# A change to a kernel

A Trainium2 kernel in raw Bass. Each change is traced through the code before it is run; then its result is given, and at the end why.

## The inputs

From the reference program:

~~~python
kernel_name = 'mk_gnn_resnorm_d4_gnn_r64_809bf7'
~~~

The reference program's inputs, by name, type and shape:

~~~text
x: float32 [100000, 64]
src: int32 [25000]
dst: int32 [25000]
edge_attr_32: float32 [25000, 32]
node_vec: float32 [100000]
L0_gnn_msg_w1: float32 [160, 64]
L0_gnn_msg_b1: float32 [64]
L0_gnn_msg_w2: float32 [64, 64]
L0_gnn_msg_b2: float32 [64]
L0_gnn_upd_w1: float32 [128, 64]
L0_gnn_upd_b1: float32 [64]
L0_gnn_upd_w2: float32 [64, 64]
L0_gnn_upd_b2: float32 [64]
L0_gnn_ln_g: float32 [64]
L0_gnn_ln_b: float32 [64]
L1_gnn_Wq: float32 [64, 64]
L1_gnn_bq: float32 [64]
L1_gnn_Wk: float32 [64, 64]
L1_gnn_bk: float32 [64]
L1_gnn_Wv: float32 [64, 64]
L1_gnn_bv: float32 [64]
L1_gnn_Wo: float32 [64, 64]
L1_gnn_bo: float32 [64]
L1_gnn_Wf: float32 [64, 64]
L1_gnn_bf: float32 [64]
L1_gnn_gamma: float32 [64]
L1_gnn_beta: float32 [64]
L3_gnn_W0: float32 [64, 64]
L3_gnn_b0: float32 [64]
L3_gnn_W1: float32 [64, 64]
L3_gnn_b1: float32 [64]
L3_gnn_W2: float32 [64, 64]
L3_gnn_b2: float32 [64]
~~~

## The kernel

This version passes the check below. Parts that the changes do not touch are left out, as marked.

~~~python
import concourse.bass as bass
from concourse import mybir
from contextlib import ExitStack
import itertools
F32 = mybir.dt.float32
I32 = mybir.dt.int32
ALU = mybir.AluOpType
ACT = mybir.ActivationFunctionType
AX = mybir.AxisListType
N = 100000
E = 25000
H = 64
# ... lines 13 to 15 left out
EPS = 1e-5
P = 128
# ... lines 18 to 26 left out
STEPS = 50
TILES = STEPS * CT
CW = CT * P
ROWS = STEPS * CW
NP = 125
NPP = N // NP
G = NPP // STEPS
DW = G * H
QN = 4
QW = (G // QN) * NP
def steps(eng, peeled=2):
    for it in range(peeled):
        yield it, it % 2, it // 2
    with eng.Fori(0, (STEPS - peeled) // 2) as i:
        yield i * 2 + peeled, 0, i + peeled // 2
        yield i * 2 + (peeled + 1), 1, i + peeled // 2
def wake(eng, sem, value, woke):
    eng.wait_ge(sem, value)
    eng.sem_inc(woke, 1)
class Chain:
    def __init__(self, eng, sem, links=0):
        self.eng, self.sem, self.links, self.step, self.n = eng, sem, links, 0, 0
    def start(self, step):
        assert self.n in (0, self.links), (self.n, self.links)
        self.step, self.n = step, 0
    def __call__(self, ins):
        self.n += 1
        ins.then_inc(self.sem, 1)
        self.eng.wait_ge(self.sem, self.step * self.links + self.n)
SCOPES = itertools.count()
def scope(nc, ctx):
    n = next(SCOPES)
    used = []
    def sem(name):
        used.append(nc.alloc_semaphore(f"{name}_{n}"))
        return used[-1]
# ... lines 63 to 67 left out
    sb = lambda name, shape, dt=F32: ctx.enter_context(nc.sbuf_tensor(f"{name}_{n}", shape, dt))
    ps = lambda name, shape: ctx.enter_context(nc.psum_tensor(f"{name}_{n}", shape, F32))
    return sb, ps, sem
def rows_of(table):
    return table.rearrange("(p n) h -> p (n h)", p=NP)
def halves(table):
    return table.rearrange("n (two h) -> (n two) h", two=2)
def over_tiles(col, width, n):
    return col.unsqueeze(2).to_broadcast([col.shape[0], n, width])
def over_rows(vec, parts, n):
    return vec[0:parts, :].unsqueeze(1).to_broadcast([parts, n, H])
def tiled(ap, n):
    return ap.rearrange("p (n h) -> p n h", n=n)
# ... lines 81 to 84 left out
def load_constants(nc, g):
    with ExitStack() as ctx:
        sb, ps, sem = scope(nc, ctx)
# ... lines 88 to 98 left out
        def _(sp):
            n = [0]
            def load(dst, src):
# ... lines 102 to 127 left out
def sort_edges(nc, g):
    with ExitStack() as ctx:
        sb, ps, sem = scope(nc, ctx)
# ... lines 131 to 151 left out
        s_dve, s_turn, s_turned, s_words = sem("dve_step"), sem("turn_ready"), sem("turned"), sem("words_stored")
        s_zero, s_next, s_same, s_keep = sem("zero_ready"), sem("next_loaded"), sem("same_ready"), sem("keep_stored")
        s_flt, s_cols, s_wr, s_out = sem("floats_ready"), sem("columns_turned"), sem("words_ready"), sem("columns_kept")
        w_pool = sem("pool_woke")
# ... lines 156 to 229 left out
        def _(pe):
            for n in range(2 * (LOGS - LOGW)):
                pe.wait_ge(s_turn, n + 1)
                src = bufs[TURNS[n]]
                for b in range(4):
                    last = pe.transpose(pT[:, b * P:(b + 1) * P], src[:, b * P:(b + 1) * P], ident[:, :])
                last.then_inc(s_turned, 1)
            pe.wait_ge(s_flt, 1)
            for n, (_, q, a) in enumerate(OUTS):
                for b in range(2):
                    last = pe.transpose(pU[n][:, b * P:(b + 1) * P], flt[:, q, a, b * P:(b + 1) * P], ident[:, :])
# ... lines 241 to 318 left out
def gather_pass(nc, g, table, width, index, keep_in, dt, fill=None):
    with ExitStack() as ctx:
        sb, ps, sem = scope(nc, ctx)
# ... lines 322 to 353 left out
def first(it, n):
    return isinstance(it, int) and it < n
def scatter_steps(pool, gather, scatter):
    for it, b, k in steps(pool, 4):
# ... lines 358 to 360 left out
    for it in (STEPS - 2, STEPS - 1):
        scatter(it, it % 2, it // 2)
def load_keep(sp, g, row, parts, keep, loaded, used, dma=None):
    for it, b, k in steps(sp):
# ... lines 365 to 369 left out
def messages(nc, g):
    with ExitStack() as ctx:
        sb, ps, sem = scope(nc, ctx)
# ... lines 373 to 378 left out
        hT = sb("hT", [H, CW])
# ... lines 380 to 382 left out
        rows = sb("sum_rows", [P, 2, CT, H])
# ... lines 384 to 391 left out
        ix_ready, turned, cat, eat, hid, act_h, msg, act_m = (sem(n) for n in (
# ... lines 393 to 395 left out
        w_pool, w_pe, w_dve = sem("pool_woke"), sem("pe_woke"), sem("dve_woke")
# ... lines 397 to 430 left out
        def _(pe):
            for it, b, k in steps(pe):
# ... lines 433 to 436 left out
                for t in range(CT):
                    last = pe.transpose(pE[:, t * P:(t + 1) * P], ea[:, b, t, :].bitcast(F32), g["ident"][:, :])
# ... lines 439 to 448 left out
                for t in range(CT):
                    last = pe.transpose(pB[:, t * H:(t + 1) * H], run[:, b, t * P:(t + 1) * P], g["ident"][0:H, 0:H])
                last.then_inc(back, 1)
        @block.scalar
        def _(act):
            for it, b, k in steps(act):
# ... lines 455 to 458 left out
                act.wait_ge(turned, it + 1)
                if not first(it, 1):
                    act.wait_ge(hid, it)
                act.activation(catT[:, :], pT[b][:, :], ACT.Copy).then_inc(cat, 1)
                act.wait_ge(hid, it + 1)
                if not first(it, 1):
                    act.wait_ge(msg, it)
                act.activation(hT[:, :], pH[:, :], ACT.Relu, bias=g["b_msg1"][:, 0:1]).then_inc(act_h, 1)
# ... lines 467 to 469 left out
                act.activation(mT[:, :], pM[:, :], ACT.Identity, bias=g["b_msg2"][:, 0:1]).then_inc(act_m, 1)
        @block.vector
        def _(dve):
            dve.tensor_scalar(g["src_x"][:, :], g["record"][:, :, ED], 2.0, None, ALU.mult)
            for it, b, k in steps(dve):
                if not first(it, 2):
                    wake(dve, turned, it - 1, w_dve)
                dve.tensor_copy(ea[:, b, :, :], g["record"][:, bass.ds(it * CT, CT), 0:ED]).then_inc(ea_ready, 1)
                wake(dve, got[b], (k + 1) * (16 * 2 * CT), w_dve)
                dve.tensor_copy(g["norm_src"][:, bass.ds(it * CT, CT)], ends[:, b, :, 0, H])
                dve.tensor_copy(g["norm_dst"][:, bass.ds(it * CT, CT)], ends[:, b, :, 1, H]).then_inc(norms, 1)
# ... lines 481 to 490 left out
                dve.tensor_tensor_scan(run[:, b, :], keep[:, b, :], mT[:, :],
                                       0.0 if first(it, 1) else run[:, 1 - b, CW - 1:CW], ALU.mult, ALU.add).then_inc(scanned, 1)
# ... lines 493 to 495 left out
                dve.tensor_copy(rows[:, b, :, :].rearrange("p t h -> p (t h)"), pB[:, :]).then_inc(rows_ready, 1)
def attention(nc, g):
    with ExitStack() as ctx:
        sb, ps, sem = scope(nc, ctx)
# ... lines 500 to 511 left out
        rows = sb("sum_rows", [P, 2, CT, H])
        pT = [ps("pT0", [P, CW]), ps("pT1", [P, CW])]
        pQ, pK, pV = ps("pQ", [H, CW]), ps("pK", [H, CW]), ps("pV", [H, CW])
        pS = ps("pS", [P, CW])
# ... lines 516 to 519 left out
        ix_ready, turned, cat, qkv, q_ready, prod_ready, score, clipped, exped, weighed = (sem(n) for n in (
            "index_staged", "ends_turned", "cat_copied", "qkv_ready", "q_biased", "prod_ready", "score_summed", "score_clipped",
            "exp_ready", "values_weighed"))
        scanned, back, rows_ready, s_dve = (sem(n) for n in ("scanned", "sums_turned_back", "sum_rows_ready", "dve_step"))
        w_pool, w_pe, w_dve = sem("pool_woke"), sem("pe_woke"), sem("dve_woke")
        block = ctx.enter_context(nc.Block())
        @block.gpsimd
        def _(pool):
# ... lines 528 to 531 left out
            def gather(it, b, k):
                if not first(it, 2):
                    wake(pool, turned, it - 1, w_pool)
                pool.tensor_copy(ix[:, 0, b, :], g["src_x"][:, bass.ds(it * CT, CT)]).then_inc(ix_ready, 1)
                pool.tensor_copy(ix[:, 1, b, :], g["dst_x"][:, bass.ds(it * CT, CT)]).then_inc(ix_ready, 1)
# ... lines 537 to 539 left out
            def scatter(it, b, k):
                if not first(it, 2):
                    wake(pool, sent[b], k * (16 * CT), w_pool)
                pool.tensor_copy(ix[:, 2, b, :], g["scat_dst_agg"][:, bass.ds(it * CT, CT)]).then_inc(ix_ready, 1)
# ... lines 544 to 547 left out
            for b in range(2):
                pool.wait_ge(sent[b], 16 * CT * STEPS // 2)
        @block.sync
        def _(sp):
            load_keep(sp, g, 0, P, keep, loaded, scanned)
            for b in range(2):
                sp.wait_ge(loaded[b], 16 * STEPS // 2)
        @block.tensor
        def _(pe):
            for it, b, k in steps(pe):
                wake(pe, got[b], (k + 1) * (16 * 2 * CT), w_pe)
                for t in range(CT):
                    last = pe.transpose(pT[b][:, t * P:(t + 1) * P], ends[:, b, t, :, :].rearrange("p e h -> p (e h)"), g["ident"][:, :])
                last.then_inc(turned, 1)
# ... lines 562 to 568 left out
                pe.matmul(pS[:, :], g["head_sum"][:, :], prod[:, :], start=True, stop=True).then_inc(score, 1)
# ... lines 570 to 572 left out
                for t in range(CT):
                    last = pe.transpose(pB[:, t * P:(t + 1) * P], run[:, b, t * P:(t + 1) * P], g["ident"][:, :])
                last.then_inc(back, 1)
        @block.scalar
        def _(act):
            for it, b, k in steps(act):
                act.wait_ge(turned, it + 1)
                if not first(it, 1):
                    act.wait_ge(qkv, it * 3)
                act.activation(catT[:, :], pT[b][:, :], ACT.Copy).then_inc(cat, 1)
# ... lines 583 to 585 left out
                act.activation(qT[:, :], pQ[:, :], ACT.Identity, bias=g["b_q"][:, 0:1]).then_inc(q_ready, 1)
# ... lines 587 to 592 left out
        def _(dve):
            link = Chain(dve, s_dve, 2)
            for it, b, k in steps(dve):
# ... lines 596 to 600 left out
                dve.scalar_tensor_tensor(prod[:, :], pK[:, :], g["b_k"][:, 0:1], qT[:, :], ALU.add, ALU.mult).then_inc(prod_ready, 1)
# ... lines 602 to 604 left out
                dve.tensor_scalar(clip[:, :], pS[:, :], 5.0, -5.0, ALU.min, ALU.max).then_inc(clipped, 1)
                wake(dve, exped, it + 1, w_dve)
                wake(dve, qkv, it * 3 + 3, w_dve)
                dve.scalar_tensor_tensor(mz[0:H, :], pV[:, :], g["b_v"][:, 0:1], e_low[:, :], ALU.add, ALU.mult).then_inc(weighed, 1)
# ... lines 609 to 614 left out
                dve.tensor_tensor_scan(run[:, b, :], keep[:, b, :], mz[:, :],
                                       0.0 if first(it, 1) else run[:, 1 - b, CW - 1:CW], ALU.mult, ALU.add).then_inc(scanned, 1)
# ... lines 617 to 622 left out
                dve.tensor_tensor(rows[:, b, :, :], sums[:, :, 0:H], rz[:, :, :], ALU.mult).then_inc(rows_ready, 1)
def spread(nc, g, table, index, keep_row, weight=None, bias=None, relu=False, scatter_to=None, scatter_ix=None, rows_to=None):
    with ExitStack() as ctx:
        sb, ps, sem = scope(nc, ctx)
# ... lines 627 to 635 left out
        rows = sb("sum_rows", [P, 2, CT, H])
# ... lines 637 to 642 left out
        ix_ready, turned, copied, prod, scaled_up = (sem(n) for n in ("index_staged", "rows_turned", "turned_copied", "product_ready", "rows_scaled"))
        scanned, back, rows_ready, s_dve = (sem(n) for n in ("scanned", "sums_turned_back", "sum_rows_ready", "dve_step"))
        w_pool, w_pe, w_dve = sem("pool_woke"), sem("pe_woke"), sem("dve_woke")
# ... lines 646 to 649 left out
        def _(pool):
            both = 2 if scatter_to is not None else 1
            def gather(it, b, k):
                if not first(it, 2):
                    wake(pool, scaled_up if weight is not None else turned, it - 1, w_pool)
                pool.tensor_copy(ix[:, 0, b, :], index[:, bass.ds(it * CT, CT)]).then_inc(ix_ready, 1)
                wake(pool, ix_ready, it * 2 - 1 if both == 2 and not first(it, 2) else it + 1, w_pool)
                gather_rows(pool, lambda t: got_rows[:, b, t, :], table, ix[:, 0], b, got[b])
            def scatter(it, b, k):
                if not first(it, 2):
                    wake(pool, sent[b], k * (16 * CT), w_pool)
                pool.tensor_copy(ix[:, 1, b, :], scatter_ix[:, bass.ds(it * CT, CT)]).then_inc(ix_ready, 1)
# ... lines 662 to 664 left out
            if scatter_to is not None:
                scatter_steps(pool, gather, scatter)
                for b in range(2):
                    pool.wait_ge(sent[b], per_row * STEPS // 2)
# ... lines 669 to 672 left out
        def _(sp):
            load_keep(sp, g, keep_row, H, keep, loaded, scanned)
            for b in range(2):
                sp.wait_ge(loaded[b], 16 * STEPS // 2)
        @block.tensor
        def _(pe):
            src = scaled if weight is not None else got_rows
            for it, b, k in steps(pe):
# ... lines 681 to 686 left out
                for t in range(CT):
                    last = pe.transpose(pT[b][:, t * P:(t + 1) * P], src[:, b, t, :], g["ident"][:, :])
                last.then_inc(turned, 1)
# ... lines 690 to 695 left out
                for t in range(CT):
                    last = pe.transpose(pB[:, t * H:(t + 1) * H], run[:, b, t * P:(t + 1) * P], g["ident"][0:H, 0:H])
                last.then_inc(back, 1)
        @block.scalar
        def _(act):
            if rows_to is not None:
                act.activation(lone[:, :], bias[0:1, :], ACT.Relu).then_inc(lone_ready, 1)
# ... lines 703 to 705 left out
            for it, b, k in steps(act):
                if weight is not None:
                    act.wait_ge(turned, it + 1)
# ... lines 709 to 711 left out
                if rows_to is not None:
                    act.wait_ge(rows_ready, it + 1)
                    act.dma_start(rows_to[bass.ds(it * CW, CW), :].rearrange("(p t) h -> p t h", t=CT),
                                  rows[:, b, :, :]).then_inc(sent[b], 16)
            if rows_to is not None:
                for b in range(2):
                    act.wait_ge(sent[b], per_row * STEPS // 2)
        @block.vector
        def _(dve):
            def scale(it, b, k):
                wake(dve, got[b], (k + 1) * (16 * CT), w_dve)
                if not first(it, 2):
                    wake(dve, turned, it - 1, w_dve)
                norm = g["norm_src"][:, bass.ds(it * CT, CT)]
                dve.tensor_tensor(scaled[:, b, :, :], got_rows[:, b, :, :], over_tiles(norm, H, CT), ALU.mult).then_inc(scaled_up, 1)
            link = Chain(dve, s_dve, 0 if weight is None else 2 if relu else 1)
            for it, b, k in steps(dve):
# ... lines 729 to 732 left out
                else:
                    wake(dve, turned, it + 1, w_dve)
# ... lines 735 to 739 left out
                dve.tensor_tensor_scan(run[:, b, :], keep[:, b, :], (pM if weight is not None else pT[b])[:, :],
                                       0.0 if first(it, 1) else run[:, 1 - b, CW - 1:CW], ALU.mult, ALU.add).then_inc(scanned, 1)
                wake(dve, back, it + 1, w_dve)
                sums = tiled(pB[:, :], CT)
                if weight is not None:
                    norm = g["norm_dst"][:, bass.ds(it * CT, CT)]
                    link(dve.tensor_tensor(normed[:, :, :], sums, over_tiles(norm, H, CT), ALU.mult))
                    if relu:
                        link(dve.tensor_tensor(biased[:, :, :], normed[:, :, :], over_rows(bias, P, CT), ALU.add))
                if not first(it, 2):
                    wake(dve, sent[b], k * per_row, w_dve)
                if weight is None:
                    dve.tensor_copy(rows[:, b, :, :], sums).then_inc(rows_ready, 1)
                elif relu:
                    dve.tensor_scalar(rows[:, b, :, :], biased[:, :, :], 0.0, None, ALU.max).then_inc(rows_ready, 1)
                else:
                    dve.tensor_tensor(rows[:, b, :, :], normed[:, :, :], over_rows(bias, P, CT), ALU.add).then_inc(rows_ready, 1)
def scatter_rows_of_nodes(nc, g):
    with ExitStack() as ctx:
        sb, ps, sem = scope(nc, ctx)
        ix = sb("ix", [P, 2, CT], I32)
        val = sb("val", [P, 2, CT], I32)
        staged, woke = sem("staged"), sem("pool_woke")
        sent = [sem("rows_sent_even"), sem("rows_sent_odd")]
        block = ctx.enter_context(nc.Block())
        @block.gpsimd
        def _(pool):
            for it, b, k in steps(pool):
                if not first(it, 2):
                    wake(pool, sent[b], k * (16 * CT), woke)
                pool.tensor_copy(val[:, b, :], g["slot_row"][:, bass.ds(it * CT, CT)])
                pool.tensor_copy(ix[:, b, :], g["scat_dst"][:, bass.ds(it * CT, CT)]).then_inc(staged, 1)
                wake(pool, staged, it + 1, woke)
                scatter_rows(pool, g["edge_row"], lambda t: val[:, b, t:t + 1], ix, b, sent[b])
            for b in range(2):
                pool.wait_ge(sent[b], 16 * CT * STEPS // 2)
def dense(nc, g, kind, x, agg, out):
    mlp, attend = kind == "mlp", kind == "attend"
    update = mlp or attend
    with ExitStack() as ctx:
# ... lines 780 to 849 stand in the diff
                    last.then_inc(turned, 1)
                def hidden(it, q):
                    wake(pe, cat, it * QN + (q + 1), w_pe)
# ... lines 853 to 876 stand in the diff
                    if mlp:
                        hidden(it, 0)
                        turn(it, b, 2)
                        hidden(it, 1)
                        project(it, b, 0)
                        turn(it, b, 3)
                        hidden(it, 2)
                        project(it, b, 1)
                        hidden(it, 3)
                    else:
                        project(it, b, 0)
                        turn(it, b, 2)
                        project(it, b, 1)
                        turn(it, b, 3)
                    project(it, b, 2)
                    project(it, b, 3)
        @block.scalar
        def _(act):
            def copy(it, q):
                act.wait_ge(turned, it * QN + (q + 1))
                if not (first(it, 1) and q < 2):
                    act.wait_ge(hid if mlp else outp, it * QN + (q - 1))
                act.activation(cT[q % 2][:, :], pT[q % 2][:, 0:QW], ACT.Copy).then_inc(cat, 1)
            def rectify(it, q):
                act.wait_ge(hid, it * QN + (q + 1))
# ... lines 902 to 916 stand in the diff
                        rectify(it, 0)
# ... lines 918 to 1074 stand in the diff
        sb, ps, sem = scope(nc, ctx)
        for name, shape in (("ident", [P, P]), ("w_msg1", [2 * H, H]), ("w_msg1e", [ED, H]), ("w_msg2", [H, H]),
                            ("w_upd1", [2 * H, H]), ("w_upd2", [H + 1, H]), ("w_out", [2 * H, H]), ("w_conv0", [H, H]),
                            ("w_conv1", [H, H]), ("w_conv2", [H, H]), ("wq", [P, H]), ("wk", [P, H]), ("wv", [P, H]),
                            ("head_sum", [H, P]), ("norm_src", [P, TILES]), ("norm_dst", [P, TILES])):
            g[name] = sb(name, shape)
        for name in ("b_msg1", "b_msg2", "b_upd1", "b_q", "b_k", "b_v"):
            g[name] = sb(name, [H, 1])
        for name in ("r_g", "r_b", "r_gamma", "r_beta", "r_bf", "r_bo", "r_c0", "r_c1", "r_c2"):
            g[name] = sb(name, [P, H])
        for name in ("edge_id", "scat_dst", "dst_id", "edge_id2", "scat_src", "slot_row", "scat_dst_agg", "dst_x", "src_x"):
            g[name] = sb(name, [P, TILES], I32)
        g["record"] = sb("record_of_slot", [P, TILES, ED + 1], I32)
        g["src_row"] = sb("src_row", [P, TILES, 1], I32)
        g["dst_id2"] = sb("dst_id2", [P, TILES, 1], I32)
        dram = lambda name, shape, dt=F32: nc.dram_tensor(name, shape, dt, kind="Internal").ap()
        g["words"] = dram("sort_words", (2, SLOTS + 8), I32)
        g["keep"] = dram("keep", (2, SLOTS + 8))
        g["records"] = dram("records", (E, ED + 1), I32)
        g["edge_row"] = dram("edge_row", (N, 1), I32)
        for name in ("A2", "A3", "X2", "X3"):
            g[name] = dram(name, (N, H))
        for name in ("XA0", "XA1"):
            g[name] = dram(name, (N, 2 * H))
        for name in ("H1", "H2"):
            g[name] = dram(name, (ROWS + 1, H))
        load_constants(nc, g)
        sort_edges(nc, g)
        gather_pass(nc, g, g["records"], ED + 1, g["edge_id"], g["record"], I32, fill=(("A2", None), ("A3", "r_c2")))
        messages(nc, g)
        dense(nc, g, "mlp", g["XA0"], None, g["XA1"])
        attention(nc, g)
        dense(nc, g, "attend", g["XA1"], None, g["X2"])
        gather_pass(nc, g, inputs["dst"], 1, g["edge_id2"], g["dst_id2"], I32)
        spread(nc, g, g["X2"], g["dst_id2"][:, :, 0], 1, scatter_to=g["A2"], scatter_ix=g["scat_src"])
        dense(nc, g, "add", g["X2"], g["A2"], g["X3"])
        scatter_rows_of_nodes(nc, g)
        gather_pass(nc, g, g["edge_row"], 1, g["record"][:, :, ED], g["src_row"], I32)
# ... lines 1113 to 1115 left out
        dense(nc, g, "add", g["X3"], g["A3"], out)
def kernel(**inputs):
    import numpy as np
    import concourse.bacc as bacc
    from concourse.bass_utils import run_bass_kernel_spmd as run
# ... lines 1121 to 1125 left out
    head_sum = (head[:, None] == head[None, :]) / float(np.sqrt(H))
    arrays = {n: np.asarray(a) for n, a in inputs.items()}
    for n in ("src", "dst"):
# ... lines 1129 to 1138 left out
~~~

## The check

Each version is built for the chip and then run in the instruction-level simulator with its race detector on. The run must end, and the outputs must be finite and agree with the reference within bounds. A version can fail by a data race, a semaphore race, a deadlock, NaN or inf, wrong values, a read of memory that it has not written, or a refusal by the build. The simulator fills memory that was never written with NaN and refuses most reads of bytes that still belong to an earlier tile. The race detector takes semaphore waits and drains, with what follows from them, as order. Queue order serves between TensorE's matmuls and transposes, except in the row-tile case below; on another engine it does not order a compute instruction's write after an earlier compute instruction's read, whatever the distance. It also counts as data races, when nothing orders them, two engines on one PSUM bank and 32-partition quadrant, reads included; two matmuls from different row tiles of one tiling mode into one bank and quadrant; and two Pool instructions in which different Q7 cores both read or both write the same 16 partitions, the cores being counted from each operand's start partition. A wait on an engine's compute instruction covers its earlier compute instructions. Most reads of SBUF or PSUM bytes last written under another tensor's name are refused, padding included.

## Change 1, to the kernel above

~~~diff
--- before.py
+++ after.py
@@ -780,70 +780,75 @@
         sb, ps, sem = scope(nc, ctx)
         xa = sb("xa", [NP, 2, G, 2 * H] if update else [NP, 2, 2, DW])
         z = sb("z", [NP, 2, DW])
-        sq = sb("sq", [NP, DW])
+        zsq = sb("zsq", [NP, DW])
         yw = 2 * H if mlp else H
         y = sb("y", [NP, 2, G, yw])
-        SUM, SQUARES, MEAN, VAR, RSTD = range(5)
-        st = sb("stats", [NP, 5, 2, G])
-        minus_half, s_half = sb("minus_half", [NP, 2, G]), sem("exponent_ready")
+        SUM, SQUARES, MEANSQ, VAR, NEGHALF, ROOT, SHIFTED, TMP, THREE_HALVES = range(9)
+        st = sb("stats", [NP, 9, 2, G])
+        which = slice(0, 2) if update else slice(1, 2)
+        MEAN, RSTD = 0, 1
+        pst = ps("pst", [NP, 2, 2, 128])
         load = [sem("loaded_even"), sem("loaded_odd")]
         store = [sem("stored_even"), sem("stored_odd")]
-        z_ready, zsq, y_ready, s_a, s_b, s_p, var_ready, rstd_ready = (sem(n) for n in (
-            "z_ready", "z_squared", "y_ready", "dve_step_h", "dve_step_z", "pool_step", "variance_ready", "rstd_ready"))
-        w_pe, w_pool, w_dve = sem("pe_woke"), sem("pool_woke"), sem("dve_woke")
+        z_ready, z_squared, z_used, y_ready, s_set, s_dve, s_pool, var_ready, root_ready = (sem(n) for n in (
+            "z_ready", "z_squared", "z_used", "y_ready", "constants_ready", "dve_step", "pool_step", "variance_ready", "root_ready"))
+        w_pe, w_pool, w_dve, w_sp = sem("pe_woke"), sem("pool_woke"), sem("dve_woke"), sem("sp_woke")
         if update:
-            h = sb("h", [NP, 2, DW])
             hsq = sb("hsq", [NP, DW])
             d = sb("d", [NP, 2, DW])
-            xb = sb("xb", [NP, DW])
+            xb = sb("xb", [NP, 2, DW])
             u = sb("u", [NP, DW])
-            xh = sb("xh", [NP, DW])
-            rb = sb("rb", [P, H])
             cT = [sb(f"cT{q}", [P, QW]) for q in range(2)]
             pT = [ps(f"pT{q}", [P, 512]) for q in range(2)]
-            turned, cat, outp, h_ready, hsqd, d_ready, xb_ready, s_rb = (sem(n) for n in (
-                "turned", "turned_copied", "rows_out", "h_ready", "h_squared", "d_ready", "biased_x_ready", "bias_ready"))
+            turned, cat, outp, hsqd, d_ready, xb_ready = (sem(n) for n in (
+                "turned", "turned_copied", "rows_out", "h_squared", "d_ready", "biased_x_ready"))
             if mlp:
+                h = sb("h", [NP, 2, DW])
                 hT = [sb(f"hT{q}", [H + 1, QW]) for q in range(2)]
                 pH = [ps(f"pH{q}", [H, 512]) for q in range(2)]
-                pO = [ps("pO", [NP, DW])]
-                pS = ps("pS", [NP, DW])
-                hid, act_h, silu, ones = sem("hidden_summed"), sem("hidden_ready"), sem("silu_ready"), sem("ones_ready")
+                pO = ps("pO", [NP, DW])
+                pS = ps("pS", [NP, DW // 2])
+                hid, act_h, silu, h_ready = sem("hidden_summed"), sem("hidden_ready"), sem("silu_ready"), sem("h_half_ready")
             else:
+                xh = sb("xh", [NP, 2, DW])
                 pO = [ps(f"pO{q}", [NP, DW]) for q in range(2)]
+                wc = sb("w_centred", [2 * H, H])
+                w_mean = sb("w_mean", [2 * H, 1])
+                bias = sb("bias_centred", [1, 8, H])
+                bias_mean = sb("bias_mean", [1, 1])
+                one = sb("one", [1, NP])
+                rstd = sb("rstd_h", [NP, G])
+                xh_ready = sem("xh_ready")
         block = ctx.enter_context(nc.Block())
         gq = G // QN
         LOADS = 16 if update else 32
+        def phases(eng):
+            yield from steps(eng, 4)
+            for it in (STEPS, STEPS + 1):
+                yield it, it % 2, it // 2
+        def tail(it):
+            return isinstance(it, int) and it >= STEPS
         @block.sync
         def _(sp):
-            def put(it, b, k):
-                sp.wait_ge(y_ready, it + 1)
-                sp.dma_start(rows_of(out)[:, bass.ds(it * (G * yw), G * yw)], y[:, b, :, :].rearrange("p n h -> p (n h)")).then_inc(store[b], 16)
             for it, b, k in steps(sp):
                 if not first(it, 2):
                     if update:
-                        sp.wait_ge(h_ready, it - 1)
-                        sp.wait_ge(xb_ready, it - 1)
+                        wake(sp, turned, (it - 1) * QN, w_sp)
+                        wake(sp, xb_ready, it - 1, w_sp)
+                        if mlp:
+                            wake(sp, h_ready, (it - 1) * 2, w_sp)
                     else:
-                        sp.wait_ge(z_ready, it - 1)
+                        wake(sp, z_ready, it - 1, w_sp)
                 if update:
                     sp.dma_start(xa[:, b, :, :].rearrange("p n h -> p (n h)"), rows_of(x)[:, bass.ds(it * (2 * DW), 2 * DW)]).then_inc(load[b], 16)
                 else:
                     sp.dma_start(xa[:, b, 0, :], rows_of(x)[:, bass.ds(it * DW, DW)]).then_inc(load[b], 16)
                     sp.dma_start(xa[:, b, 1, :], rows_of(agg)[:, bass.ds(it * DW, DW)]).then_inc(load[b], 16)
-                if not first(it, 2):
-                    put(it - 2, b, k - 1)
-            for it in (STEPS - 2, STEPS - 1):
-                put(it, it % 2, it // 2)
-            for b in range(2):
-                sp.wait_ge(store[b], 16 * STEPS // 2)
         if update:
             @block.tensor
             def _(pe):
                 def turn(it, b, q):
-                    if q < 2 and not first(it, 1):
-                        wake(pe, cat, it * QN + (q - 1), w_pe)
-                    elif q >= 2:
+                    if not (first(it, 1) and q < 2):
                         wake(pe, cat, it * QN + (q - 1), w_pe)
                     for j in range(gq):
                         last = pe.transpose(pT[q % 2][:, j * NP:(j + 1) * NP], xa[:, b, q * gq + j, :], g["ident"][0:NP, 0:NP])
@@ -853,24 +858,28 @@
                     if not (first(it, 1) and q < 2):
                         wake(pe, act_h, it * QN + (q - 1), w_pe)
                     pe.matmul(pH[q % 2][:, 0:QW], g["w_upd1"][:, :], cT[q % 2][:, :], start=True, stop=True).then_inc(hid, 1)
+                def biases(it, b):
+                    if not first(it, 2):
+                        wake(pe, xh_ready, it - 1, w_pe)
+                    for half in range(2):
+                        pe.matmul(pO[b][:, half * 512:(half + 1) * 512], one[:, :], bias[:, :, :].rearrange("p n h -> p (n h)"), start=True, stop=False)
                 def project(it, b, q):
                     if mlp:
                         wake(pe, act_h, it * QN + (q + 1), w_pe)
-                        if q == 0 and not first(it, 1):
-                            wake(pe, silu, it, w_pe)
-                        left, right, o = hT[q % 2], g["w_upd2"], pO[0]
+                        if q % 2 == 0 and not first(it, 1):
+                            wake(pe, silu, it * 2 + (q // 2 - 1), w_pe)
+                        left, right, o = hT[q % 2], g["w_upd2"], pO
                     else:
                         wake(pe, cat, it * QN + (q + 1), w_pe)
-                        if q == 0 and not first(it, 2):
-                            wake(pe, h_ready, it - 1, w_pe)
-                        left, right, o = cT[q % 2], g["w_out"], pO[b]
+                        left, right, o = cT[q % 2], wc, pO[b]
                     for j in range(gq):
                         c = (q * gq + j) * H
-                        last = pe.matmul(o[:, c:c + H], left[:, j * NP:(j + 1) * NP], right[:, :], start=True, stop=True)
+                        last = pe.matmul(o[:, c:c + H], left[:, j * NP:(j + 1) * NP], right[:, :], start=mlp, stop=True)
                     last.then_inc(outp, 1)
-                if mlp:
-                    pe.wait_ge(ones, 1)
+                pe.wait_ge(s_set, 1)
                 for it, b, k in steps(pe):
+                    if attend:
+                        biases(it, b)
                     wake(pe, load[b], (k + 1) * LOADS, w_pe)
                     turn(it, b, 0)
                     turn(it, b, 1)
@@ -902,15 +911,18 @@
                 if not (first(it, 1) and q < 2):
                     act.wait_ge(outp, it * QN + (q - 1))
                 act.activation(hT[q % 2][0:H, :], pH[q % 2][:, 0:QW], ACT.Relu, bias=g["b_upd1"][:, 0:1]).then_inc(act_h, 1)
-            def square_z(it, b):
-                act.wait_ge(z_ready, it + 1)
-                if not (update or first(it, 1)):
-                    act.wait_ge(var_ready, it)
-                elif update and not first(it, 1):
-                    act.wait_ge(var_ready, it + 1)
-                act.activation(sq[:, :], z[:, b, :], ACT.Square).then_inc(zsq, 1)
-            for it, b, k in steps(act):
-                if update:
+            def weigh(it, half):
+                act.wait_ge(outp, it * QN + (2 * half + 2))
+                if not (first(it, 1) and half == 0):
+                    act.wait_ge(h_ready, it * 2 + half)
+                act.activation(pS[:, :], pO[:, half * 512:(half + 1) * 512], ACT.Silu).then_inc(silu, 1)
+            def put(it, b):
+                act.wait_ge(y_ready, it + 1)
+                act.dma_start(rows_of(out)[:, bass.ds(it * (G * yw), G * yw)], y[:, b, :, :].rearrange("p n h -> p (n h)")).then_inc(store[b], 16)
+            if mlp:
+                act.wait_ge(s_set, 1)
+            for it, b, k in phases(act):
+                if update and not tail(it):
                     copy(it, 0)
                     copy(it, 1)
                     if mlp:
@@ -918,157 +930,167 @@
                         copy(it, 2)
                         rectify(it, 1)
                         copy(it, 3)
+                        weigh(it, 0)
                         rectify(it, 2)
                         rectify(it, 3)
-                        act.wait_ge(outp, it * QN + QN)
-                        if not first(it, 1):
-                            act.wait_ge(h_ready, it)
-                        act.activation(pS[:, :], pO[0][:, :], ACT.Silu).then_inc(silu, 1)
+                        weigh(it, 1)
                     else:
                         copy(it, 2)
                         copy(it, 3)
-                    if not first(it, 1):
-                        square_z(it - 1, 1 - b)
-                    act.wait_ge(h_ready, it + 1)
-                    if not first(it, 1):
-                        act.wait_ge(var_ready, it)
-                    act.activation(hsq[:, :], h[:, b, :], ACT.Square).then_inc(hsqd, 1)
-                else:
-                    square_z(it, b)
-            if update:
-                square_z(STEPS - 1, 1)
+                if not first(it, 1):
+                    act.wait_ge(var_ready, it)
+                if not first(it, 2):
+                    act.wait_ge(z_ready, it - 1)
+                    act.activation(zsq[:, :], z[:, b, :], ACT.Square).then_inc(z_squared, 1)
+                if update and not tail(it):
+                    if mlp:
+                        act.wait_ge(h_ready, it * 2 + 2)
+                    else:
+                        act.wait_ge(outp, it * QN + QN)
+                    act.activation(hsq[:, :], h[:, b, :] if mlp else pO[b][:, :], ACT.Square).then_inc(hsqd, 1)
+                if not mlp:
+                    act.wait_ge(var_ready, it + 1)
+                    act.activation(st[:, ROOT, which, :], st[:, VAR, which, :], ACT.Sqrt).then_inc(root_ready, 1)
+                if not first(it, 3):
+                    put(it - 3, 1 - b)
+            put(STEPS - 1, 1)
+            for b in range(2):
+                act.wait_ge(store[b], 16 * STEPS // 2)
         @block.gpsimd
         def _(pool):
-            link = Chain(pool, s_p, 2 if attend else 1)
-            pool.memset(minus_half[:, :, :], -0.5).then_inc(s_half, 1)
-            pool.wait_ge(s_half, 1)
-            def inverse_root(it, which):
+            link = Chain(pool, s_pool, 12 if mlp else 1 if attend else 0)
+            def inverse_root(it):
                 wake(pool, var_ready, it + 1, w_pool)
-                pool.tensor_tensor(st[:, RSTD, which, :], st[:, VAR, which, :], minus_half[:, which, :], ALU.pow).then_inc(rstd_ready, 1)
-            for it, b, k in steps(pool):
-                if update:
-                    X = xa[:, b, :, 0:H]
-                else:
-                    X, A = tiled(xa[:, b, 0, :], G), tiled(xa[:, b, 1, :], G)
-                Z = tiled(z[:, b, :], G)
-                wake(pool, load[b], (k + 1) * LOADS, w_pool)
-                if not update:
-                    if not first(it, 2):
-                        wake(pool, y_ready, it - 1, w_pool)
-                    pool.tensor_tensor(Z, X, A, ALU.add).then_inc(z_ready, 1)
-                    if not first(it, 1):
-                        inverse_root(it - 1, slice(1 - b, 2 - b))
+                r, t = st[:, ROOT, :, :], st[:, TMP, :, :]
+                for n in range(3):
+                    link(pool.tensor_tensor(t, r, r, ALU.mult))
+                    link(pool.tensor_tensor(t, t, st[:, NEGHALF, :, :], ALU.mult))
+                    link(pool.tensor_tensor(t, t, st[:, THREE_HALVES, :, :], ALU.add))
+                    last = pool.tensor_tensor(r, r, t, ALU.mult)
+                    if n < 2:
+                        link(last)
+                last.then_inc(root_ready, 1)
+            for it, b, k in phases(pool):
+                if tail(it):
+                    if mlp:
+                        link.start(it)
+                        inverse_root(it)
+                        link.n = link.links
                     continue
                 link.start(it)
+                if not update:
+                    wake(pool, load[b], (k + 1) * LOADS, w_pool)
+                    if not first(it, 2):
+                        wake(pool, z_used, it - 1, w_pool)
+                    pool.tensor_tensor(z[:, b, :], xa[:, b, 0, :], xa[:, b, 1, :], ALU.add).then_inc(z_ready, 1)
+                    continue
+                if mlp:
+                    inverse_root(it)
+                wake(pool, load[b], (k + 1) * LOADS, w_pool)
+                if not first(it, 2):
+                    wake(pool, z_ready if mlp else xh_ready, it - 1, w_pool)
+                pool.tensor_tensor(tiled(xb[:, b, :], G), xa[:, b, :, 0:H],
+                                   over_rows(g["r_b" if mlp else "r_beta"], NP, G), ALU.add).then_inc(xb_ready, 1)
+                wake(pool, d_ready, it + 1, w_pool)
                 if not first(it, 1):
                     wake(pool, z_ready, it, w_pool)
-                pool.tensor_tensor(tiled(xb[:, :], G), X, over_rows(g["r_b" if mlp else "r_beta"], NP, G), ALU.add).then_inc(xb_ready, 1)
-                left = xb
-                if attend:
-                    wake(pool, h_ready, it + 1, w_pool)
+                link(pool.tensor_tensor(tiled(u[:, :], G), tiled(d[:, b, :], G),
+                                        over_rows(g["r_g" if mlp else "r_gamma"], NP, G), ALU.mult))
+                if mlp:
                     wake(pool, xb_ready, it + 1, w_pool)
-                    link(pool.tensor_tensor(xh[:, :], xb[:, :], h[:, b, :], ALU.add))
-                    left = xh
-                inverse_root(it, slice(0, 2))
-                wake(pool, d_ready, it + 1, w_pool)
-                if attend:
-                    link(pool.tensor_tensor(tiled(u[:, :], G), tiled(d[:, b, :], G), over_rows(g["r_gamma"], NP, G), ALU.mult))
                 else:
-                    link(pool.tensor_tensor(tiled(u[:, :], G), tiled(d[:, b, :], G), over_rows(g["r_g"], NP, G), ALU.mult))
-                    wake(pool, xb_ready, it + 1, w_pool)
-                if not first(it, 2):
-                    wake(pool, y_ready, it - 1, w_pool)
-                pool.tensor_tensor(z[:, b, :], u[:, :], left[:, :], ALU.add).then_inc(z_ready, 1)
-            if update:
-                inverse_root(STEPS, slice(0, 2))
-            else:
-                inverse_root(STEPS - 1, slice(1, 2))
+                    wake(pool, xh_ready, it + 1, w_pool)
+                if not first(it, 2):
+                    wake(pool, z_used, it - 1, w_pool)
+                pool.tensor_tensor(z[:, b, :], u[:, :], (xb if mlp else xh)[:, b, :], ALU.add).then_inc(z_ready, 1)
         @block.vector
         def _(dve):
-            la, lb = Chain(dve, s_a, 5), Chain(dve, s_b, 2)
             if mlp:
                 dve.memset(y[:, :, :, H:2 * H], 0.0)
-                for q in range(2):
-                    last = dve.memset(hT[q][H:H + 1, :], 1.0)
-                last.then_inc(ones, 1)
-            if update:
-                dve.memset(st[:, :, :, :], 0.0).then_inc(s_rb, 1)
-                dve.wait_ge(s_rb, 1)
+                dve.memset(hT[0][H:H + 1, :], 1.0)
+                dve.memset(hT[1][H:H + 1, :], 1.0)
+            setup = Chain(dve, sem("setup_step"))
+            setup(dve.memset(st[:, :, :, :], 0.0))
+            setup(dve.memset(st[:, THREE_HALVES, :, :], 1.5))
             if attend:
-                dve.tensor_tensor(rb[:, :], g["r_bf"][:, :], g["r_bo"][:, :], ALU.add).then_inc(s_rb, 1)
-                dve.wait_ge(s_rb, 2)
-            def row_sum(link, kind, which, rows):
-                link(dve.tensor_reduce(st[:, kind, which, :], rows, AX.X, ALU.add))
-            def variance(link, which):
-                mean, var = st[:, MEAN, which, :], st[:, VAR, which, :]
-                link(dve.tensor_scalar(mean, st[:, SUM, which, :], 1.0 / H, None, ALU.mult))
-                link(dve.tensor_tensor(var, mean, mean, ALU.mult))
-                link(dve.scalar_tensor_tensor(var, st[:, SQUARES, which, :], 1.0 / H, var, ALU.mult, ALU.subtract))
-                dve.tensor_scalar(var, var, 0.0, EPS, ALU.max, ALU.add).then_inc(var_ready, 1)
-            def normalise(which, src, dst, done):
-                for j in range(G):
-                    last = dve.tensor_scalar(dst[:, j, 0:H], src[:, j * H:(j + 1) * H],
-                                             st[:, MEAN, which, j:j + 1], st[:, RSTD, which, j:j + 1], ALU.subtract, ALU.mult)
-                last.then_inc(done, 1)
-            def h_sum(it, b, k):
+                rb = bias[:, 0, :]
+                setup(dve.tensor_reduce(w_mean[:, :], g["w_out"][:, :], AX.X, ALU.add))
+                setup(dve.tensor_scalar(w_mean[:, :], w_mean[:, :], 1.0 / H, None, ALU.mult))
+                setup(dve.tensor_scalar(wc[:, :], g["w_out"][:, :], w_mean[:, 0:1], None, ALU.subtract))
+                setup(dve.tensor_tensor(rb, g["r_bf"][0:1, :], g["r_bo"][0:1, :], ALU.add))
+                setup(dve.tensor_reduce(bias_mean[:, :], rb, AX.X, ALU.add))
+                setup(dve.tensor_scalar(bias_mean[:, :], bias_mean[:, :], 1.0 / H, None, ALU.mult))
+                setup(dve.tensor_scalar(rb, rb, bias_mean[:, 0:1], None, ALU.subtract))
+                setup(dve.tensor_copy(bias[:, 1:8, :], bias[:, 0:1, :].to_broadcast([1, 7, H])))
+                setup(dve.memset(one[:, :], 1.0))
+            dve.sem_inc(s_set, 1)
+            link = Chain(dve, s_dve, 6 if mlp else 4)
+            def row_stat(kind, which, rows):
+                return dve.tensor_reduce(st[:, kind, which, :], tiled(rows, G), AX.X, ALU.add)
+            def by(kind, which):
+                return over_tiles(pst[:, kind, which, 0:G], H, G)
+            def variance():
+                s, m, v = st[:, SUM, which, :], st[:, MEANSQ, which, :], st[:, VAR, which, :]
+                dve.tensor_scalar(pst[:, MEAN, which, 0:G], s, 1.0 / H, None, ALU.mult)
+                link(dve.scalar_tensor_tensor(m, s, -1.0 / (H * H), s, ALU.mult, ALU.mult))
+                link(dve.scalar_tensor_tensor(v, st[:, SQUARES, which, :], 1.0 / H, m, ALU.mult, ALU.add))
                 if mlp:
-                    wake(dve, silu, it + 1, w_dve)
+                    link(dve.tensor_scalar(v, v, 0.0, EPS, ALU.max, ALU.add))
+                    dve.tensor_scalar(st[:, NEGHALF, which, :], v, -0.5, None, ALU.mult)
+                    shifted = st[:, SHIFTED, which, :].bitcast(I32)
+                    link(dve.tensor_scalar(shifted, v.bitcast(I32), 1, None, ALU.logical_shift_right))
+                    dve.tensor_scalar(st[:, ROOT, which, :].bitcast(I32), shifted, -1.0, float(0x5F3759DF), ALU.mult, ALU.add).then_inc(var_ready, 1)
+                else:
+                    dve.tensor_scalar(v, v, 0.0, EPS, ALU.max, ALU.add).then_inc(var_ready, 1)
+            for it, b, k in phases(dve):
+                link.start(it)
+                h_too = update and not tail(it)
+                z_too = not first(it, 2)
+                if h_too and mlp:
                     wake(dve, load[b], (k + 1) * LOADS, w_dve)
-                    dve.tensor_tensor(tiled(h[:, b, :], G), tiled(pS[:, :], G), xa[:, b, :, 0:H], ALU.add).then_inc(h_ready, 1)
+                    for half in range(2):
+                        n = slice(half * (G // 2), (half + 1) * (G // 2))
+                        wake(dve, silu, it * 2 + (half + 1), w_dve)
+                        dve.tensor_tensor(tiled(h[:, b, :], G)[:, n, :], tiled(pS[:, :], G // 2), xa[:, b, n, 0:H], ALU.add).then_inc(h_ready, 1)
+                if z_too:
+                    wake(dve, z_ready, it - 1, w_dve)
+                    last = row_stat(SUM, 1, z[:, b, :])
+                if h_too and mlp:
+                    wake(dve, h_ready, it * 2 + 2, w_dve)
+                    last = row_stat(SUM, 0, h[:, b, :])
+                if z_too:
+                    wake(dve, z_squared, it - 1, w_dve)
+                    last = row_stat(SQUARES, 1, zsq[:, :])
+                if h_too:
+                    wake(dve, hsqd, it + 1, w_dve)
+                    last = row_stat(SQUARES, 0, hsq[:, :])
+                if not h_too and not z_too:
+                    last = dve.memset(st[:, SUM, 1, :], 0.0)
+                link(last)
+                variance()
+                if z_too:
+                    if not first(it, 4):
+                        wake(dve, store[b], (k - 1) * 16, w_dve)
+                    dve.tensor_tensor(y[:, b, :, 0:H], tiled(z[:, b, :], G), by(MEAN, 1), ALU.subtract).then_inc(z_used, 1)
+                if h_too and not first(it, 2):
+                    wake(dve, z_ready, it - 1, w_dve)
+                if h_too and mlp:
+                    dve.tensor_tensor(tiled(d[:, b, :], G), tiled(h[:, b, :], G), by(MEAN, 0), ALU.subtract)
+                wake(dve, root_ready, it + 1, w_dve)
+                if mlp:
+                    link(dve.tensor_copy(pst[:, RSTD, which, 0:G], st[:, ROOT, which, :]))
+                    if h_too:
+                        dve.tensor_tensor(tiled(d[:, b, :], G), tiled(d[:, b, :], G), by(RSTD, 0), ALU.mult).then_inc(d_ready, 1)
                 else:
-                    wake(dve, outp, it * QN + QN, w_dve)
-                    if not first(it, 2):
-                        wake(dve, z_ready, it - 1, w_dve)
-                    dve.tensor_tensor(tiled(h[:, b, :], G), tiled(pO[b][:, :], G), over_rows(rb, NP, G), ALU.add).then_inc(h_ready, 1)
-                wake(dve, h_ready, it + 1, w_dve)
-                row_sum(la, SUM, 0, tiled(h[:, b, :], G))
-            def z_sum(it, b, which):
-                wake(dve, z_ready, it + 1, w_dve)
-                row_sum(lb, SUM, which, tiled(z[:, b, :], G))
-            def z_squares(it, link, which):
-                wake(dve, zsq, it + 1, w_dve)
-                row_sum(link, SQUARES, which, tiled(sq[:, :], G))
-            def z_norm(it, b, k, which):
-                if not first(it, 2):
-                    wake(dve, store[b], k * 16, w_dve)
-                normalise(which, z[:, b, :], y[:, b, :, :], y_ready)
-            if update:
-                for it, b, k in steps(dve):
-                    la.start(it)
-                    h_sum(it, b, k)
-                    if not first(it, 1):
-                        lb.start(it - 1)
-                        z_sum(it - 1, 1 - b, 1)
-                    wake(dve, hsqd, it + 1, w_dve)
-                    row_sum(la, SQUARES, 0, tiled(hsq[:, :], G))
-                    if not first(it, 1):
-                        z_squares(it - 1, lb, 1)
-                    variance(la, slice(0, 2))
-                    if not first(it, 2):
-                        wake(dve, z_ready, it - 1, w_dve)
-                    wake(dve, rstd_ready, it + 1, w_dve)
-                    normalise(0, h[:, b, :], tiled(d[:, b, :], G), d_ready)
-                    if not first(it, 1):
-                        z_norm(it - 1, 1 - b, k - 1 if b == 0 else k, 1)
-                la.start(STEPS)
-                lb.start(STEPS - 1)
-                z_sum(STEPS - 1, 1, 1)
-                z_squares(STEPS - 1, lb, 1)
-                variance(la, slice(0, 2))
-                wake(dve, rstd_ready, STEPS + 1, w_dve)
-                z_norm(STEPS - 1, 1, STEPS // 2 - 1, 1)
-            else:
-                for it, b, k in steps(dve):
-                    la.start(it)
-                    wake(dve, z_ready, it + 1, w_dve)
-                    row_sum(la, SUM, b, tiled(z[:, b, :], G))
-                    if not first(it, 1):
-                        wake(dve, rstd_ready, it, w_dve)
-                        z_norm(it - 1, 1 - b, k - 1 if b == 0 else k, 1 - b)
-                    z_squares(it, la, b)
-                    variance(la, slice(b, b + 1))
-                wake(dve, rstd_ready, STEPS, w_dve)
-                z_norm(STEPS - 1, 1, STEPS // 2 - 1, 1)
+                    if h_too:
+                        dve.reciprocal(rstd[:, :], st[:, ROOT, 0, :])
+                    link(dve.reciprocal(pst[:, RSTD, 1, 0:G], st[:, ROOT, 1, :]))
+                    if h_too:
+                        dve.tensor_tensor(tiled(d[:, b, :], G), tiled(pO[b][:, :], G), over_tiles(rstd[:, :], H, G), ALU.mult).then_inc(d_ready, 1)
+                        wake(dve, xb_ready, it + 1, w_dve)
+                        dve.tensor_tensor(xh[:, b, :], pO[b][:, :], xb[:, b, :], ALU.add).then_inc(xh_ready, 1)
+                if z_too:
+                    dve.tensor_tensor(y[:, b, :, 0:H], y[:, b, :, 0:H], by(RSTD, 1), ALU.mult).then_inc(y_ready, 1)
 def program(nc, inputs, out):
     g = {"in": inputs}
     with ExitStack() as ctx:
~~~

### Trace

1. Hunks in order.
- Buffers: `sq`→`zsq`; `st` grows to 9 rows; `pst` is new in PSUM; `xb` becomes two slots; `pS` is halved. Attend gains `wc`, `bias`, `one`, `rstd` and a two-slot `xh`, and loses `h`.
- `phases` adds trips 50 and 51. SP loses its stores.
- PE: `biases` is added, `project` gets `start=mlp`, and the `silu` waits go per half.
- ACT: `weigh` per half, squares, Sqrt for the non-mlp kinds, stores (`put`).
- Pool: the power becomes a Newton chain on `s_pool`, links 12/1/0, with tail trips.
- DVE: setup chain, bit-trick seed, one `link` chain of 6/4, z handled two trips late.

2. Sizes. NPP = 800, G = 16, DW = 1024. PSUM for mlp: `pst` 2·2·128·4 = 2048 B is 1 bank, `pT` 2, `pH` 2, `pO` 2, `pS` 1, so 8 of 8. Attend: 1 + 2 + 4 = 7. In SBUF, mlp trades `xh` for the second `xb` slot, so growth is small. Attend grows by about 3 KiB, but its `y` is 8 KiB narrower than that of mlp. Space closes.

3. Operands. Does any VectorE instruction take two PSUM tensors? `d` takes `h` and `by(MEAN, 0)`; `y` takes `z` or `y` with `pst`; `xh` takes `pO[b]` and `xb`; the h sum takes `pS` and `xa`. Each has one, which the Trainium skill's PSUM page allows. Pool touches `st`, `d`, `u`, `xb`, `xh`, `z`, `xa` and the row vectors in `g`, all SBUF. PSUM writes by VectorE are fp32. No illegality shows.

4. Setup. `setup` has links 0, so the waits are 1, 2, 3 and so on. The `y` and `hT` memsets precede it on DVE, and a wait on a later instruction covers them. `dve.sem_inc(s_set, 1)` comes after the last wait. PE, and ACT for mlp, wait on `s_set`. `THREE_HALVES` is written before any `var_ready`. Closed.

5. Seed arithmetic. `shifted` times -1 plus 0x5F3759DF runs in fp32, so it rounds a value near 2^30 by tens of units. Three Newton steps remove that. At trip 0 the z statistics are zero from the memset, giving a variance of EPS, which is finite. Closed.

6. mlp PE and ACT order. `project(it, b, 0)` waits for `silu` ≥ 2·it − 1, which is half 0 of the previous trip; q = 2 waits for 2·it, half 1. `weigh(it, 0)` waits for `outp` 4·it + 2. The project 1 that supplies it needs `act_h` 4·it + 2, issued by `rectify(it, 1)` earlier on ACT. `hidden(it, 2)`, ahead of project 1 on PE, needs `cat` 4·it + 3, also issued earlier. No cycle. ACT reads bank 0 of `pO` while PE fills bank 1, so the banks differ.

7. Slot reuse for mlp.
- `z[b]` is rewritten after `z_used` ≥ it − 1, and DVE had by then waited for `z_squared`.
- `d[b]` waits for `z_ready` ≥ it − 1.
- `zsq` and `hsq` are rewritten after `var_ready` ≥ it.
- `y[b]` at it ≥ 4 waits for `store[b]` ≥ (k − 1)·16, the store of z index it − 4, which ACT issues in trip it − 1.
- Puts run 0 to 46 in the main trips, then 47, 48 and 49. The counts close.

8. DVE chain count for mlp. Links: `last`, `m`, `v`, the clamp, `shifted`, the `RSTD` copy: 6, on tail trips also. For non-mlp: `last`, `m`, `v`, `RSTD`: 4. These agree with `6 if mlp else 4`.

9. Pool chain count for mlp. `link = Chain(pool, s_pool, 12 if mlp else ...)`. In `inverse_root`, n = 0 links t, t, t and r, 4; n = 1 the same, 8; n = 2 links three, 11. The final r goes to `last.then_inc(root_ready, 1)` alone, without `s_pool`. A main trip then links `u`, 12. Trip 0 ends at 12, trip 1 at 24, trip 49 at 600. Waits in trip 25 run 301 to 312 and are met.

10. Does the tail keep the count? Trip 50: `link.start(50)`, then `inverse_root(50)`. Its waits are 601 to 611, and `s_pool` ends at 611. There is no `u` on this path: the code runs `link.n = link.links` and `continue`. That assignment changes a Python number so that the assert in `start` passes; it issues no increment.

11. Trip 51: `link.start(51)` sets step 51 and n 0. The first multiply increments `s_pool` from 611 to 612. Its wait is `self.step * self.links + self.n` = 51·12 + 1 = 613. Nobody else increments `s_pool`, and Pool's next instruction that would is behind this wait. Pool stops.

12. Is trip 51 reached, and does something depend on it? `phases` yields both STEPS and STEPS + 1, and Pool takes the `tail` branch with `if mlp` for each. The `var_ready` 52 for trip 51 comes from DVE, which needs `root_ready` 51 from trip 50, `z_ready` 50 and `z_squared` 50, and these fire. So Pool gets past its first wake and meets the 613 wait. DVE then waits for `root_ready` ≥ 52 for ever, `y_ready` stays at 49, and ACT's `put(STEPS - 1, 1)` waits for 50 for ever.

13. Remaining kinds. Attend's Pool uses one link per main trip and issues none in the tail. Add uses 0 links. In attend, `biases` opens each 512-column bank with `start=True` and the projections add with `start=False`; the next `biases` on that slot waits for `xh_ready` ≥ it − 1, after the ACT square and both DVE reads. Centring `h` shifts z by a per-row constant that the second normalisation removes. The mlp call runs first.

14. Weighing. The memory orders traced for mlp close, and no operand looks refused. The tail of the mlp Pool chain is one increment short on every schedule: 612 against a wait for 613. The forecast is a hang in the last trip of the first `dense` call.

Verdict before the run: it deadlocks (chance of passing: 3 in 100).

### Result

The version deadlocked.

~~~text
DeadlockException: Deadlock detected!
simulate(): machine quiescent with 16 timeline(s) still parked — deadlock:
  core 0 I-2508: parked on SemWait { wait: SyncWait { sync_type: semaphore, id: 107, ant_name: Some("y_ready_5"), wait_mode: sem_ge_imm, wait_value: Some(50), wait_reg: None }, receive_overhead_ns: 4 }
  core 0 I-2851: parked on SemWait { wait: SyncWait { sync_type: semaphore, id: 110, ant_name: Some("pool_step_5"), wait_mode: sem_ge_imm, wait_value: Some(613), wait_reg: None }, receive_overhead_ns: 35 }
  core 0 I-3231: parked on SemWait { wait: SyncWait { sync_type: semaphore, id: 112, ant_name: Some("root_ready_5"), wait_mode: sem_ge_imm, wait_value: Some(52), wait_reg: None }, receive_overhead_ns: 11 }
  core 0 I-3243: parked on SemWait { wait: SyncWait { sync_type: semaphore, id: 97, ant_name: Some("barrier_Pool_Activation_PE_DVE_SP_release"), wait_mode: sem_ge_imm, wait_value: Some(1), wait_reg: None }, receive_overhead_ns: 12 }
[cut]
~~~

## Why change 1 failed

Another version passed the same check. Against the failing version:

~~~diff
--- before.py
+++ after.py
@@ -874,7 +874,7 @@
                         left, right, o = cT[q % 2], wc, pO[b]
                     for j in range(gq):
                         c = (q * gq + j) * H
-                        last = pe.matmul(o[:, c:c + H], left[:, j * NP:(j + 1) * NP], right[:, :], start=mlp, stop=True)
+                        last = pe.matmul(o[:, c:c + H], left[:, j * NP:(j + 1) * NP], right[:, :], start=mlp, stop=mlp or (q * gq + j) % 8 == 7)
                     last.then_inc(outp, 1)
                 pe.wait_ge(s_set, 1)
                 for it, b, k in steps(pe):
@@ -959,7 +959,8 @@
         @block.gpsimd
         def _(pool):
             link = Chain(pool, s_pool, 12 if mlp else 1 if attend else 0)
-            def inverse_root(it):
+            tail_link = Chain(pool, sem("pool_tail_step"))
+            def inverse_root(it, link):
                 wake(pool, var_ready, it + 1, w_pool)
                 r, t = st[:, ROOT, :, :], st[:, TMP, :, :]
                 for n in range(3):
@@ -973,9 +974,7 @@
             for it, b, k in phases(pool):
                 if tail(it):
                     if mlp:
-                        link.start(it)
-                        inverse_root(it)
-                        link.n = link.links
+                        inverse_root(it, tail_link)
                     continue
                 link.start(it)
                 if not update:
@@ -985,7 +984,7 @@
                     pool.tensor_tensor(z[:, b, :], xa[:, b, 0, :], xa[:, b, 1, :], ALU.add).then_inc(z_ready, 1)
                     continue
                 if mlp:
-                    inverse_root(it)
+                    inverse_root(it, link)
                 wake(pool, load[b], (k + 1) * LOADS, w_pool)
                 if not first(it, 2):
                     wake(pool, z_ready if mlp else xh_ready, it - 1, w_pool)
~~~

For mlp, `Chain(pool, s_pool, 12 ...)` makes each wait `self.step * self.links + self.n`, so a trip must issue exactly 12 increments before the next trip's first wait can be met. A main trip issues 11 in `inverse_root` (4 + 4 + 3; the last multiply goes to `root_ready` only) plus one for `u`. After trips 0 to 49, `pool_step` is 600.

Tail trip 50 runs only `inverse_root(it)`, waits 601 to 611, and leaves the semaphore at 611. `link.n = link.links` then changes only the builder's Python counter, so the assert in `start` passes while no increment is issued. In trip 51 the first multiply raises the semaphore to 612 and Pool waits for 613, the value in the message. DVE stays at `root_ready` 52, and the wait for `y_ready` 50 stays parked as well.

The repair gives the tail its own `tail_link` with links 0, whose waits are simply 1 to 22 across the two tail trips, and passes the chain into `inverse_root`. The forged count is gone, so this is a cure. The passing version also changes `stop` on the projections, but for mlp it stays True, so that line plays no part in this hang. The rule comes from the code. A chip would hang too, since nothing else increments this semaphore; not run.

The trace in hindsight. The forecast was right. Steps 9 to 11 decided it: 600 after trip 49, 611 after trip 50, 612 against a wait for 613. The message shows the parked wait for 613; the counts 600, 611 and 612 follow from the code. Step 12's stalled `root_ready` 52 and `y_ready` 50 are also confirmed. The bank and chain sums recount correctly: 8 banks for mlp, and 6 and 4 links on DVE. Step 13's attend and add kinds were not reached in this run, so the result settles nothing about them, nor about whether the old `stop=True` on the attend projections, which the passing version changes, would have been accepted. The mlp call comes before both in `program`.

To carry over. When a semaphore chain computes its waits as trips times a fixed number of links, count the real increments on every added short or tail trip; setting the builder's counter by hand silences its assert but adds nothing to the semaphore.
